# A change to a kernel

A Trainium2 kernel in raw Bass. Each change is traced through the code before it is run; then its result is given, and at the end why.

## The inputs

From the reference program:

~~~python
kernel_name = 'mk_vit_tower_cls_d2_tok_img768_r4_31c7b2'
~~~

The reference program's inputs, by name, type and shape:

~~~text
x: float32 [32, 3, 128, 128]
cls_tok: float32 [1, 1, 192]
L0_tok_a1_n1g: float32 [147]
L0_tok_a1_n1b: float32 [147]
L0_tok_a1_kqvw: float32 [147, 192]
L0_tok_a1_kqvb: float32 [192]
L0_tok_a1_projw: float32 [64, 64]
L0_tok_a1_projb: float32 [64]
L0_tok_a1_n2g: float32 [64]
L0_tok_a1_n2b: float32 [64]
L0_tok_a1_w1: float32 [64, 64]
L0_tok_a1_b1: float32 [64]
L0_tok_a1_w2: float32 [64, 64]
L0_tok_a1_b2: float32 [64]
L0_tok_a1_w: float32 [32, 64]
L0_tok_a2_n1g: float32 [576]
L0_tok_a2_n1b: float32 [576]
L0_tok_a2_kqvw: float32 [576, 192]
L0_tok_a2_kqvb: float32 [192]
L0_tok_a2_projw: float32 [64, 64]
L0_tok_a2_projb: float32 [64]
L0_tok_a2_n2g: float32 [64]
L0_tok_a2_n2b: float32 [64]
L0_tok_a2_w1: float32 [64, 64]
L0_tok_a2_b1: float32 [64]
L0_tok_a2_w2: float32 [64, 64]
L0_tok_a2_b2: float32 [64]
L0_tok_a2_w: float32 [32, 64]
L0_tok_proj_w: float32 [576, 192]
L0_tok_proj_b: float32 [192]
L0_attn_QW_w: float32 [192, 192]
L0_attn_QW_b: float32 [192]
L0_attn_KW_w: float32 [192, 192]
L0_attn_KW_b: float32 [192]
L0_attn_VW_w: float32 [192, 192]
L0_attn_VW_b: float32 [192]
L0_attn_OW_w: float32 [192, 192]
L0_attn_OW_b: float32 [192]
L0_ffn_ln1_g: float32 [192]
L0_ffn_ln1_b: float32 [192]
L0_ffn_qkv_w: float32 [576, 192]
L0_ffn_proj_w: float32 [192, 192]
L0_ffn_proj_b: float32 [192]
L0_ffn_ln2_g: float32 [192]
L0_ffn_ln2_b: float32 [192]
L0_ffn_gate_w: float32 [8, 192]
L0_ffn_gate_b: float32 [8]
L0_ffn_w1: float32 [8, 768, 192]
L0_ffn_b1: float32 [8, 768]
L0_ffn_w2: float32 [8, 192, 768]
L0_ffn_b2: float32 [8, 192]
L1_attn_A_w1: float32 [192, 384]
L1_attn_A_b1: float32 [384]
L1_attn_A_w2: float32 [384, 16]
L1_attn_A_b2: float32 [16]
L1_attn_B_w1: float32 [192, 384]
L1_attn_B_b1: float32 [384]
L1_attn_B_w2: float32 [384, 16]
L1_attn_B_b2: float32 [16]
L1_attn_C_w1: float32 [192, 384]
L1_attn_C_b1: float32 [384]
L1_attn_C_w2: float32 [384, 16]
L1_attn_C_b2: float32 [16]
L1_attn_d_w1: float32 [192, 192]
L1_attn_d_b1: float32 [192]
L1_attn_d_w2: float32 [192, 192]
L1_attn_d_b2: float32 [192]
L1_attn_D_param: float32 [192]
L1_attn_log_dt: float32 [192]
L1_ffn_Wg: float32 [8, 192]
L1_ffn_bg: float32 [8]
L1_ffn_W1: float32 [8, 469, 192]
L1_ffn_W2: float32 [8, 469, 192]
L1_ffn_W3: float32 [8, 192, 469]
~~~

## The kernel

This version passes the check below. Parts that the changes do not touch are left out, as marked.

~~~python
from contextlib import ExitStack
import concourse.bass as bass
from concourse import mybir
from concourse.alu_op_type import AluOpType as ALU
ACT = mybir.ActivationFunctionType
F32 = mybir.dt.float32
I32, U32 = mybir.dt.int32, mybir.dt.uint32
AX_X = mybir.AxisListType.X
PARTS = 128
BANK = 512
IMAGES, CHANNELS, SIDE = 32, 3, 128
EMB, FEATS = 64, 32
EPS = 1e-5
def dram(ap, offset, dims):
    return bass.AP(ap.tensor, offset, [list(d) for d in dims])
# ... lines 16 to 18 left out
def wait(eng, sem, n):
    if not isinstance(n, int) or n > 0:
        eng.wait_ge(sem, n)
class Stage:
    def __init__(self, nc, ctx, name):
        self.nc, self.ctx, self.name = nc, ctx, name
    def sbuf(self, name, shape, dtype=F32):
        return self.ctx.enter_context(self.nc.sbuf_tensor(f"{self.name}_{name}", shape, dtype))
    def psum(self):
        return self.ctx.enter_context(self.nc.psum_tensor(f"{self.name}_psum", [PARTS, 8 * BANK], F32))
    def sem(self, name):
        return self.nc.alloc_semaphore(name=f"{self.name}_{name}")
# ... lines 31 to 40 left out
        st = Stage(nc, ctx, "a2w")
        self.ident = st.sbuf("ident", [PARTS, PARTS])
# ... lines 43 to 47 left out
        self.b2, self.projb = st.sbuf("b2", [PARTS, EMB]), st.sbuf("projb", [PARTS, EMB])
        self.mask = st.sbuf("mask", [PARTS, 4])
        self.mhalf, self.epst = st.sbuf("mhalf", [PARTS, 4]), st.sbuf("eps", [PARTS, 4])
# ... lines 51 to 58 left out
        self.s_clear, self.s_w, self.s_raw, self.s_brow, self.s_gain, self.s_turn, self.s_wt, self.s_feat = (
            st.sem(n) for n in ("clear", "w", "raw", "brow", "gain", "turn", "wt", "feat"))
# ... lines 61 to 119 left out
        nc, two, three = self.nc, 2 * BANK, 3 * BANK
# ... lines 121 to 144 left out
        nc, two, three = self.nc, 2 * BANK, 3 * BANK
# ... lines 146 to 172 left out
def patches(nc, name, image, rows_c, dst, w, later):
    quads, tiles, steps = 2, 8, IMAGES
    KERN, MAIN, REM, SLOT = 147, 126, 21, 32
    COLS = 256
# ... lines 177 to 181 left out
    with ExitStack() as ctx:
        st = Stage(nc, ctx, name)
        ps = st.psum()
        ident = later.ident
        W = st.sbuf("W", [PARTS, COLS])
# ... lines 187 to 191 left out
        b2 = st.sbuf("b2", [PARTS, EMB])
        mhalf = st.sbuf("mhalf", [PARTS, 8])
        epst = st.sbuf("eps", [PARTS, 8])
        X = [st.sbuf(f"X{p}", [PARTS, 21, 35]) for p in range(2)]
        H = st.sbuf("H", [PARTS, tiles, MAIN])
        R = st.sbuf("R", [PARTS, tiles, SLOT])
        stats = st.sbuf("stats", [PARTS, tiles, 6])
        mv = st.sbuf("mv", [PARTS, tiles, 2])
        rstd = st.sbuf("rstd", [PARTS, tiles])
# ... lines 201 to 221 left out
            dve.wait_ge(s["stat"], tiles * (i + 1))
# ... lines 223 to 242 left out
        def copy(eng, i, p):
            eng.dma_start(dram(rows_c, i * IMG + 2 * LINE, [(SIDE, CHANNELS), (LINE, SIDE), (1, SIDE)]),
                          dram(image, i * (CHANNELS * SIDE * SIDE), [(SIDE * SIDE, CHANNELS), (SIDE, SIDE), (1, SIDE)])).then_inc(s["copied%d" % p], 16)
        def load(eng, i, p):
            wait(eng, s["norm"], i - 1)
            eng.sem_inc(s["load"], 1)
            eng.wait_ge(s["copied%d" % p], twice(16, i, p))
            eng.sem_inc(s["load"], 1)
            for ob, (x0, n) in enumerate(SPANS):
                eng.dma_start(X[p][32 * ob:32 * ob + 32, :, x0:x0 + n],
                              dram(rows_c, i * IMG + 32 * ob - 2 + x0, [(4 * LINE, 32), (SIDE, 21), (1, n)])).then_inc(s["x_in%d" % p], 16)
        with ExitStack() as ctx2:
# ... lines 255 to 272 left out
            WB = s2.sbuf("WB", [PARTS, 2 * FEATS])
# ... lines 274 to 278 left out
            NG, NW, NV = 2, 13, 10
# ... lines 280 to 306 left out
            def _(act):
                copy(act, 0, 0)
                act.wait_ge(s["edge"], 1)
                for end in (0, SIDE + 2):
                    act.dma_start(dram(rows_c, end * LINE, [(IMG, IMAGES), (1, 2 * LINE)]), zeros[:]).then_inc(s_pad, 16)
                copy(act, 1, 1)
                act.wait_ge(s_pad, 32)
                for i in range(EARLY):
                    act.wait_ge(s["edge"], i + 2)
                    load(act, i, i)
# ... lines 317 to 440 left out
        one = st.sbuf("one", [PARTS, FEATS])
        same = st.sbuf("same", [PARTS, 4, FEATS])
# ... lines 443 to 451 left out
        yT = st.sbuf("yT", [PARTS, tiles // 2, PARTS])
        G = st.sbuf("G", [PARTS, tiles // 2, PARTS])
# ... lines 454 to 473 left out
        block = ctx.enter_context(nc.Block())
# ... lines 475 to 484 left out
                sp.sem_inc(s["load"], 1)
# ... lines 486 to 528 left out
            nc.vector.tensor_copy(same[:], spread(one[:], 1, 4)).then_inc(s["same"], 1)
# ... lines 530 to 778 left out
DIM, SEQ, HALF = 192, 65, 96
TOKENS = IMAGES * SEQ
TILE, NTILE = 104, 20
def tokens(nc, later, dst, h0, cls, rows, known, ahead):
    tiles, steps, width = 4, IMAGES // 2, 577
    dim, main, COLS = 576, 512, 256
# ... lines 785 to 790 left out
        st = Stage(nc, ctx, "a2")
        ps = st.psum()
        ident, W, PW, projw1, w1, w2, b1, b2 = later.ident, later.W, later.PW, later.projw1, later.w1, later.w2, later.b1, later.b2
        projb, mask, mhalf, epst, X = later.projb, later.mask, later.mhalf, later.epst, later.X
# ... lines 795 to 797 left out
        stats = st.sbuf("stats", [PARTS, tiles, 2, 6])
        mv, rstd = pair("mv", [PARTS, tiles, 2]), pair("rstd", [PARTS, tiles])
# ... lines 800 to 812 left out
        yT, G = st.sbuf("yT", [PARTS, 2, PARTS]), st.sbuf("G", [PARTS, 2, PARTS])
# ... lines 814 to 822 left out
        PIECES, PER = 5, NTILE // 5
# ... lines 824 to 834 left out
        block = ctx.enter_context(nc.Block())
        @block.sync
        def _(sp):
            def load(i):
                if i >= 2:
                    sp.wait_ge(s["norm"], i - 1)
                    later.load_x(sp, i, range(IN_DMAS))
# ... lines 842 to 931 left out
                dve.wait_ge(s["stat"], tiles * (i + 1))
# ... lines 933 to 937 left out
            def normalise(i):
                dve.wait_ge(s["rstd1"], i + 1)
                wait(dve, s["t2"], i - 1)
                for j in range(tiles):
                    nc.vector.tensor_scalar(hN[i % 2][:, j, :], X[i % 2][:, j, 0:main], mv[i % 2][:, j, 0:1], rstd[i % 2][:, j:j + 1],
                                            ALU.subtract, ALU.mult)
                for j in range(tiles):
                    last = nc.vector.tensor_scalar(hR[i % 2][:, 2 * (j % 2) + j // 2, 0:EMB - 1], X[i % 2][:, j, main:dim - 1], mv[i % 2][:, j, 0:1],
                                                   rstd[i % 2][:, j:j + 1], ALU.subtract, ALU.mult)
                last.then_inc(s["norm"], 1)
# ... lines 948 to 1272 left out
        st = Stage(nc, ctx, name)
# ... lines 1274 to 1278 left out
        self.s_w = st.sem("w")
# ... lines 1280 to 1289 left out
        with self.nc.allow_non_contiguous_dma(reason="columns of biases and of the norm's gain and bias"):
# ... lines 1291 to 1302 left out
def attention(nc, name, raw, rows, known, stats, w, wts, second, fetch=None, ahead=None):
    HG = 6
    with ExitStack() as ctx:
        st = Stage(nc, ctx, name)
        ident = st.sbuf("ident", [PARTS, PARTS])
# ... lines 1308 to 1315 left out
        with ExitStack() as ctx2:
# ... lines 1317 to 1321 left out
            W = s2.sbuf("W", [PARTS, 2, 3 * PARTS + DIM])
# ... lines 1323 to 1328 left out
            COLS, NCH, WB, VAT = 416, 5, 4, 3 * PARTS
# ... lines 1330 to 1339 left out
            def _(sp):
                sp.dma_start(WO[HALF:HALF + 1, 1, :], dram(w["b"]["o"], 0, [(DIM, 1), (1, DIM)])).then_inc(s_w, 16)
                sp.dma_start(rawo[:], dram(*wts.weight("o", 0), [(DIM, HALF), (HALF * DIM, 2), (1, DIM)])).then_inc(s_w, 16)
                if fetch:
                    fetch(sp)
# ... lines 1345 to 1431 left out
            def _(act):
# ... lines 1433 to 1437 left out
                turned = ps[:, WB * BANK:(WB + 2) * BANK].rearrange("p (b k c) -> p b k c", k=2, c=PARTS)
# ... lines 1439 to 1511 left out
                def _(sp):
                    ahead(sp)
# ... lines 1514 to 1520 left out
                        nc.gpsimd.tensor_copy(pT[m % 2][:, :, :, MAIN], lateP[:, 2 * m * SLOTS:2 * (m + 1) * SLOTS].rearrange("p (n s) -> p s n", n=2)).then_inc(s["late"], 1)
# ... lines 1522 to 1645 left out
            def _(pe):
                for i in range(NTILE):
                    wait(pe, s_res, i - 7)
                    for kb in range(2):
                        last = nc.tensor.matmul(ps[0:TILE, (i % 8) * BANK:(i % 8) * BANK + DIM], oT[0:HALF + kb, kb, TILE * i:TILE * i + TILE],
                                                WO[0:HALF + kb, kb, :], start=(kb == 0), stop=(kb == 1))
                    last.then_inc(s_pr, 1)
            @block.vector
            def _(dve):
                for i in range(NTILE):
                    dve.wait_ge(s_pr, i + 1)
                    nc.vector.tensor_tensor(rows[:, i, :], ps[0:TILE, (i % 8) * BANK:(i % 8) * BANK + DIM], rows[:, i, :], ALU.add).then_inc(s_res, 1)
                    if i >= 1:
                        dve.wait_ge(s_res, i)
                        nc.vector.bn_stats(stats[:, i - 1, :], rows[:, i - 1, :])
                dve.wait_ge(s_res, NTILE)
                nc.vector.bn_stats(stats[:, NTILE - 1, :], rows[:, NTILE - 1, :])
STATE = 16
class NormedColumns:
    BANKS = 2
    PER = 4
    COPIES = 2 * (NTILE // PER)
    PIECES = [(0, 4), (4, 12), (12, 20)]
    def __init__(self, nc, st, ps, src, rows, xT, ident, xn, affine=None, raw=None, known=None, halves=True):
        self.nc, self.ps, self.src, self.rows, self.xT, self.ident, self.xn = nc, ps, src, rows, xT, ident, xn
        self.affine, self.raw = affine, raw
        self.known, self.halves = known, halves
        self.stats = st.sbuf("norm_stats", [TILE, NTILE, 6]) if known is None else None
        self.tmp = st.sbuf("norm_tmp", [TILE, 4, NTILE])
        self.rstd1 = st.sbuf("norm_rstd1", [TILE, NTILE]) if raw is not None else None
        self.rstd = st.sbuf("norm_rstd", [TILE, NTILE])
        self.mhalf = st.sbuf("norm_mhalf", [TILE, NTILE])
        self.gb = st.sbuf("norm_gb", [HALF, 2, 2])
        self.loaded, self.gains, self.ident_done, self.consts, self.stat, self.moment, self.root, self.normed, self.in_psum, self.turned = (
            st.sem("norm_" + n) for n in ("loaded", "gains", "ident", "consts", "stat", "moment", "root", "normed", "in_psum", "turned"))
    def load(self, sp):
        if self.src is not None:
            sp.dma_start(self.rows[:], dram(self.src, 0, [(DIM, TILE), (TILE * DIM, NTILE), (1, DIM)])).then_inc(self.loaded, 16)
        if self.affine:
            with self.nc.allow_non_contiguous_dma(reason="columns of the norm's gain and bias"):
                for n in range(2):
                    for kb in range(2):
                        sp.dma_start(self.gb[:, n, kb:kb + 1], dram(self.affine[n], HALF * kb, [(1, HALF), (1, 1)])).then_inc(self.gains, 16)
# ... lines 1689 to 1691 left out
    def ones(self, act, other=None):
        act.wait_ge(self.consts, 1)
        for to in (self.xT if self.halves else None, other):
            if to is not None:
                self.nc.scalar.mul(to[HALF:HALF + 1, :, :].rearrange("p a c -> p (a c)"), self.mhalf[HALF:HALF + 1, 0:1].broadcast_to([1, 2 * TOKENS]), -2.0)
    def roots(self, pool):
        pool.wait_ge(self.consts, 1)
        pool.wait_ge(self.moment, 7 if self.raw is None else 8)
        for n, out in ((2, self.rstd),) if self.raw is None else ((3, self.rstd), (2, self.rstd1)):
            for a, b in self.PIECES:
                self.nc.gpsimd.tensor_tensor(out[:, a:b], self.tmp[:, n, a:b], self.mhalf[:, a:b], ALU.pow).then_inc(self.root, 1)
    def normalise(self, dve, meanwhile=None):
        nc, tmp = self.nc, self.tmp
        frm = self.rows if self.raw is None else self.raw
        if self.src is not None:
            dve.wait_ge(self.loaded, 16)
        stats = self.known
        if stats is None:
            stats = self.stats
# ... lines 1711 to 1727 left out
    def turn(self, pe, then=None):
# ... lines 1729 to 1746 left out
    def copy(self, act, then=None):
        if self.affine:
            act.wait_ge(self.gains, 64)
        for n in range(self.COPIES):
            g, kb = n // 2, n % 2
            act.wait_ge(self.in_psum, n + 1)
# ... lines 1753 to 1755 left out
            if self.affine:
                self.nc.scalar.activation(out, got, ACT.Identity, scale=self.gb[:, 0, kb:kb + 1], bias=self.gb[:, 1, kb:kb + 1]).then_inc(self.turned, 1)
            else:
                last = self.nc.scalar.copy(out, got)
                if kb and not self.halves:
                    last = self.nc.scalar.copy(self.xT[EMB:PARTS, kb, self.PER * TILE * g:self.PER * TILE * (g + 1)], got)
                last.then_inc(self.turned, 1)
            if then and kb == 1 and g >= 1:
# ... lines 1764 to 1770 stand in the diff
    SPAN = SEQ + 1
    COLS = IMAGES * SPAN
    HCOLS = COLS // 2
    NCH = DIM // 8
    UNITS = 2 * NCH
    QUAD = 4 * SPAN
    CLAMP = -32.0
    OFF = 200.0
    NEWEST = 3
    def tokens(t):
        return t.rearrange("p (i c) -> p i c", c=SPAN)[:, :, 1:SPAN]
    with ExitStack() as ctx:
        st = Stage(nc, ctx, name)
        ident = st.sbuf("ident", [PARTS, PARTS])
        ST = st.sbuf("ST", [HALF + STATE, 2, COLS])
        EW = st.sbuf("EW", [HALF + STATE, NCH, PARTS])
# ... lines 1787 to 1794 stand in the diff
            W1 = s2.sbuf("W1", [HALF + 1, 2, 1344])
            W2 = s2.sbuf("W2", [PARTS, 3, 3, STATE])
            W2d = s2.sbuf("W2d", [HALF, 2, DIM])
            b2 = s2.sbuf("b2", [PARTS, 1])
            b2d = s2.sbuf("b2d", [HALF, 2])
            dt = s2.sbuf("dt", [HALF, 2])
            ldt = s2.sbuf("ldt", [HALF, 2])
            dtr = s2.sbuf("dtr", [HALF + STATE, DIM])
# ... lines 1803 to 1858 stand in the diff
                for kb in range(2):
# ... lines 1860 to 1872 stand in the diff
                dve.wait_ge(s_sel, 2)
                for q in range(4):
                    nc.vector.tensor_copy(SEL[:, q, 8 * q:8 * q + 8], R8[:]).then_inc(s_sel, 1)
                dve.wait_ge(s_dt, 1)
                nc.vector.tensor_scalar(dtr[HALF:HALF + STATE, :], dtr[HALF:HALF + STATE, :], -1.0, None, ALU.mult).then_inc(s_dtr, 1)
                dve.wait_ge(s_dtr, 1)
                nc.vector.tensor_tensor(EW[HALF:HALF + STATE, :, :].rearrange("p j (n r) -> p j n r", r=8),
# ... lines 1880 to 1886 stand in the diff
                dve.wait_ge(norm.turned, norm.COPIES)
                dve.wait_ge(s_edge, 4)
                dve.wait_ge(s_e2, NB2 * groups)
                for kb in range(2):
# ... lines 1891 to 1906 stand in the diff
                    for k in range(3):
                        for i, (_, slot, ft) in enumerate(slots):
                            last = nc.tensor.matmul(ps[32 * slot:32 * slot + STATE, 4 * BANK:4 * BANK + GROUP], W2[:, i, k, :], hid[g % 2][:, ft + k, :],
                                                    start=(k == 0), stop=(k == 2))
                            if k == 2:
                                last.then_inc(s_l2, 1)
                    for mb in range(2):
                        for kb in range(2):
                            last = nc.tensor.matmul(ps[0:HALF, (5 + mb) * BANK:(5 + mb) * BANK + GROUP], W2d[:, kb, HALF * mb:HALF * mb + HALF],
# ... lines 1916 to 1922 stand in the diff
                        for kb in range(2):
                            k = HALF + kb
                            last = nc.tensor.matmul(ps[0:rows_, (n % 4) * BANK:(n % 4) * BANK + GROUP], W1[0:k, kb, c0:c0 + rows_],
                                                    xT[0:k, kb, GROUP * g:GROUP * g + GROUP], start=(kb == 0), stop=(kb == 1))
                        last.then_inc(s_l1, 1)
                    if g >= 1:
                        layer2(g - 1)
# ... lines 1930 to 1941 stand in the diff
                        return t.rearrange("p (i c) -> p i c", c=SPAN)[:, 4 * g:4 * g + 4, 1:SPAN]
                    for i, (_, slot, _) in enumerate(slots):
                        p = slice(32 * slot, 32 * slot + STATE)
                        got = ps[p, 4 * BANK:4 * BANK + GROUP].rearrange("p (i c) -> p i c", c=SEQ)
                        if i < 2:
                            nc.scalar.activation(here(BC[p, :]), got, ACT.Identity, bias=b2[p, 0:1]).then_inc(s_e2, 1)
                        else:
                            nc.scalar.activation(ST[p].rearrange("p k (i c) -> p k i c", c=SPAN)[:, :, 4 * g:4 * g + 4, 1:SPAN], spread(got, 1, 2),
                                                 ACT.Abs, bias=b2[p, 0:1]).then_inc(s_e2, 1)
                    for mb in range(2):
                        act.wait_ge(s_l2, NL2 * g + 4 + mb)
                        nc.scalar.activation(ratio[:, mb, GROUP * g:GROUP * (g + 1)], ps[0:HALF, (5 + mb) * BANK:(5 + mb) * BANK + GROUP], ACT.Identity,
# ... lines 1954 to 1959 stand in the diff
                        if g >= 2 and ft == 0:
# ... lines 1961 to 1966 stand in the diff
                for kb in range(2):
                    act.wait_ge(s_cl, kb + 1)
                    nc.scalar.activation(ratio[:, kb, :], ratio[:, kb, :], ACT.Exp, scale=-1.0).then_inc(s_exp, 1)
                for kb in range(2):
                    act.wait_ge(s_exp, kb + 1)
                    nc.scalar.activation(tokens(ST[0:HALF, kb, :]), ratio[:, kb, :].rearrange("p (i c) -> p i c", c=SEQ), ACT.Ln, bias=1.0).then_inc(s_ln, 1)
        with ExitStack() as ctx2:
# ... lines 1974 to 1976 left out
            X = [s2.sbuf(f"X{p}", [PARTS, HCOLS]) for p in range(2)]
# ... lines 1978 to 1984 left out
            Y = [ps[:, (6 + p) * BANK:(6 + p) * BANK + QUAD] for p in range(2)]
            def unit(n):
                h, j = divmod(n, NCH)
                return h, j, slice(HCOLS * h, HCOLS * (h + 1))
            block = ctx2.enter_context(nc.Block())
            @block.sync
            def _(sp):
                def lay_out(e):
                    h, q = divmod(e, NCH // 4)
                    sp.wait_ge(s_ev, e + 1)
                    for g in range(4):
                        at = 4 * SEQ * (4 * h + g)
# ... lines 1997 to 2005 stand in the diff
                    lay_out(e)
# ... lines 2007 to 2023 stand in the diff
                inputs(0)
                for n in range(UNITS):
# ... lines 2026 to 2032 left out
            def _(act):
                def evacuate(e):
                    act.wait_ge(s_acc, 4 * (e + 1))
                    nc.scalar.copy(yS[:, e, :].rearrange("p (i c) -> p i c", c=SEQ), tokens(Y[e % 2])).then_inc(s_ev, 1)
                for n in range(UNITS):
                    act.wait_ge(s_e, n + 1)
                    nc.scalar.activation(E[n % 2], E[n % 2], ACT.Exp).then_inc(s_coef, 1)
                    if n % 4 == 2 and n >= 6:
                        evacuate((n - 6) // 4)
                evacuate(UNITS // 4 - 1)
# ... lines 2043 to 2064 left out
        with ExitStack() as ctx2:
            s2 = Stage(nc, ctx2, name + "_last")
            ps = s2.psum()
            s_t, s_res = s2.sem("t"), s2.sem("res")
            block = ctx2.enter_context(nc.Block())
            @block.tensor
            def _(pe):
                for i in range(NTILE):
# ... lines 2073 to 2079 stand in the diff
                for i in range(NTILE):
                    dve.wait_ge(s_t, i + 1)
                    nc.vector.tensor_tensor(rows[:, i, :], ps[0:TILE, (i % 8) * BANK:(i % 8) * BANK + DIM], rows[:, i, :], ALU.add).then_inc(s_res, 1)
                    if i >= 1:
                        dve.wait_ge(s_res, i)
                        nc.vector.bn_stats(stats[:, i - 1, :], rows[:, i - 1, :])
# ... lines 2086 to 2091 stand in the diff
        self.nc, self.w, self.depth = nc, w, depth
        self.hidden = 469 if gated else 768
        self.parts = 2 if gated else 1
# ... lines 2095 to 2098 left out
        self.s_in = [st.sem(f"in{p}") for p in range(depth)]
        self.ndma = self.parts * (2 if self.left else 1) + 1
    def load(self, eng, e):
        p, rest = e % self.depth, self.whole * PARTS
        for part in range(self.parts):
            frm = self.w["w1"][part]
            eng.dma_start(self.first[p][:, part, 0:self.whole, :],
                          dram(frm, e * (self.hidden * DIM), [(DIM, PARTS), (PARTS * DIM, self.whole), (1, DIM)])).then_inc(self.s_in[p], 16)
            if self.left:
                eng.dma_start(self.first[p][0:self.left, part, self.whole, :], dram(frm, e * (self.hidden * DIM) + rest * DIM, [(DIM, self.left), (1, DIM)])).then_inc(self.s_in[p], 16)
# ... lines 2109 to 2115 stand in the diff
    hidden = 469 if gated else 768
    fts = [(c, min(PARTS, hidden - c)) for c in range(0, hidden, PARTS)]
# ... lines 2118 to 2130 stand in the diff
        BIAS = hidden + third
        W1 = st.sbuf("W1", [PARTS, EXPERTS, 2 * cut] if gated else [PARTS, EXPERTS, BIAS + nft])
        W1r = st.sbuf("W1r", [PARTS, EXPERTS, cut]) if gated else None
        W2 = st.sbuf("W2", [PARTS, nft, EXPERTS, DIM])
        B2 = None if gated else st.sbuf("B2", [PARTS, EXPERTS, DIM])
        with ExitStack() as ctx2:
            s2 = Stage(nc, ctx2, name + "_route")
            xT = s2.sbuf("xT", [TILE, 2, TOKENS])
            xn = s2.sbuf("xn", [TILE, NTILE, DIM])
# ... lines 2140 to 2158 left out
            ones = s2.sbuf("ones", [TILE, TILE])
# ... lines 2160 to 2180 left out
            s_g, s_keep, s_zero, s_gt, s_gts, s_lg, s_cst, s_v, s_oh, s_rank, s_slot, s_exp, s_inv, s_up = (
# ... lines 2182 to 2410 left out
        with ExitStack() as ctx2:
# ... lines 2412 to 2414 left out
            X = [s2.sbuf(f"X{p}", [PARTS, XW]) for p in range(RING)]
# ... lines 2416 to 2418 left out
            G = None if direct else s2.sbuf("G", [PARTS, hidden])
            act_out = s2.sbuf("act_out", [PARTS, hidden]) if gated else G
            Y = [s2.sbuf(f"Y{p}", [PARTS, DIM]) for p in range(2)]
# ... lines 2422 to 2425 left out
            s_gb, s_xt, s_xts, s_xu, s_l1, s_g1, s_g2, s_gt, s_gts, s_l2, s_y = (
# ... lines 2427 to 2429 left out
            def turned(kb):
                return ps[:, PARTS * kb:PARTS * kb + PARTS]
# ... lines 2432 to 2470 left out
                def _(sp):
                    def body(t, n):
                        if live(t):
                            wait(sp, s_l1, 2 * (t - RING + 1))
                            e = expert(sp, t)
                            sp.dma_start(mine[n][:], W1r[:, bass.ds(e, 1), :].rearrange("p a c -> p (a c)")).then_inc(s_mine[n], 16)
                    schedule(sp, body)
# ... lines 2478 to 2503 left out
            def _(pe):
                def turn(t, n):
# ... lines 2506 to 2611 left out
            def _(dve):
                if not gated:
                    dve.wait_ge(s_gb, 64)
                def columns(t, p):
# ... lines 2616 to 2635 left out
                def body(t, n):
# ... lines 2637 to 2640 left out
                    if live(m) and not direct:
                        dve.wait_ge(s_gt, t)
                        wait(dve, s_l2, m - 1)
# ... lines 2644 to 2651 left out
                    if live(t) and gated:
                        dve.wait_ge(s_l1, 2 * t + 2)
                        dve.wait_ge(s_g1, t + 1)
# ... lines 2655 to 2689 stand in the diff
    def under(prefix, names):
        return {n: a[prefix + n] for n in names}
    xrows = scratch("xrows", [IMAGES, SIDE + 4, CHANNELS, SIDE])
# ... lines 2693 to 2695 left out
    gains = scratch("gains", [DIM, IMAGES * (SEQ + 1)])
    bandc = scratch("bandc", [2 * STATE, IMAGES * (SEQ + 1)])
    xs = scratch("xs", [TOKENS + 1, 2 * DIM])
    ys = scratch("ys", [8192, DIM])
    performer_names = ("n1g", "n1b", "kqvw", "kqvb", "projw", "projb", "n2g", "n2b", "w1", "b1", "w2", "b2", "w")
    ssm_names = [m + s for m in "ABCd" for s in ("_w1", "_b1", "_w2", "_b2")] + ["D_param", "log_dt"]
    first = {"w": {c: (a["L0_attn_" + c.upper() + "W_w"], 0) for c in "qkvo"}, "b": {c: a["L0_attn_" + c.upper() + "W_b"] for c in "qkvo"}}
    second = {"w": {c: (a["L0_ffn_qkv_w"], DIM * i) for i, c in enumerate("qkv")}, "b": {"o": a["L0_ffn_proj_b"]},
              "lng": a["L0_ffn_ln1_g"], "lnb": a["L0_ffn_ln1_b"]}
    second["w"]["o"] = (a["L0_ffn_proj_w"], 0)
    moe = {"gate_w": a["L0_ffn_gate_w"], "gate_b": a["L0_ffn_gate_b"], "w1": [a["L0_ffn_w1"]], "b1": a["L0_ffn_b1"],
# ... lines 2707 to 2713 stand in the diff
            def fetch(sp):
                for e in range(early.depth):
                    early.load(sp, e)
            with nc.cleanup_on_exit(), ExitStack() as ctx2:
                atw = AttentionWeights(nc, ctx2, "atw", first, False)
                with nc.cleanup_on_exit(), ExitStack() as ctx3:
                    later = Later(nc, ctx3, t1, under("L0_tok_a2_", performer_names), a["L0_tok_proj_w"], a["L0_tok_proj_b"])
                    with nc.cleanup_on_exit():
                        patches(nc, "a1", a["x"], xrows, t1, under("L0_tok_a1_", performer_names), later)
                    with nc.cleanup_on_exit():
                        tokens(nc, later, t2, h0, a["cls_tok"], h_a, stats_b, atw.load)
                with nc.cleanup_on_exit():
                    attention(nc, "at", None, h_a, stats_b, stats_a, first, atw, False, fetch, faw.load)
# ... lines 2727 to 2742 stand in the diff
    from concourse.bass_utils import run_bass_kernel_spmd
    nc = bacc.Bacc("TRN2", target_bir_lowering=False, num_devices=1)
# ... lines 2745 to 2749 left out
~~~

## The check

Each version is built for the chip and then run in the instruction-level simulator with its race detector on. The run must end, and the outputs must be finite and agree with the reference within bounds. A version can fail by a data race, a semaphore race, a deadlock, NaN or inf, wrong values, a read of memory that it has not written, or a refusal by the build. The simulator fills memory that was never written with NaN and refuses most reads of bytes that still belong to an earlier tile.

## Change 1, to the kernel above

~~~diff
--- before.py
+++ after.py
@@ -1764,7 +1764,7 @@
                 then(g - 1)
         if then:
             then(self.COPIES // 2 - 1)
-def state_space(nc, name, rows, known, stats, gains, bandc, w, fetch):
+def state_space(nc, name, rows, score, ys, known, stats, gains, bandc, w, fetch):
     GROUP = 4 * SEQ
     groups = TOKENS // GROUP
     NL1 = 11
@@ -1787,8 +1787,21 @@
         SEL = st.sbuf("SEL", [PARTS, 4, 32])
         brep = st.sbuf("brep", [PARTS, COLS])
         crep = st.sbuf("crep", [PARTS, COLS])
-        yT = st.sbuf("yT", [HALF, 2, TOKENS])
-        s_rep = st.sem("rep")
+        yT = st.sbuf("yT", [TILE, 2, TOKENS])
+        BC = st.sbuf("BC", [32 + STATE, COLS])
+        G = st.sbuf("G", [HALF, 2, COLS])
+        s_rep = [st.sem(f"rep{h}") for h in range(2)]
+        s_band = [st.sem(f"band{h}") for h in range(2)]
+        s_gw = [[st.sem(f"gw{h}{kb}") for kb in range(2)] for h in range(2)]
+        def send_band(sp, h):
+            for i in range(2):
+                sp.dma_start(dram(bandc, i * STATE * COLS + HCOLS * h, [(COLS, STATE), (1, HCOLS)]),
+                             BC[32 * i:32 * i + STATE, HCOLS * h:HCOLS * (h + 1)]).then_inc(s_band[h], 16)
+        def fetch_band(sp, h):
+            sp.wait_ge(s_band[h], 32)
+            for i, rep in enumerate((brep, crep)):
+                sp.dma_start(rep[:, HCOLS * h:HCOLS * (h + 1)],
+                             dram(bandc, i * STATE * COLS + HCOLS * h, [(COLS, STATE), (0, 8), (1, HCOLS)])).then_inc(s_rep[h], 16)
         with ExitStack() as ctx2:
             s2 = Stage(nc, ctx2, name + "_mlp")
             xT = s2.sbuf("xT", [HALF + 1, 2, TOKENS])
@@ -1803,56 +1816,55 @@
             Db = s2.sbuf("Db", [TILE, DIM])
             R8 = s2.sbuf("R8", [PARTS, 8])
             hid = [s2.sbuf(f"hid{p}", [PARTS, NL1, GROUP]) for p in range(2)]
-            BC = s2.sbuf("BC", [32 + STATE, COLS])
-            ratio = s2.sbuf("ratio", [HALF, 2, TOKENS])
-            G = s2.sbuf("G", [HALF, 2, COLS])
+            wide = s2.sbuf("wide", [TILE, 2, TOKENS])
+            ratio = wide[0:HALF]
             xn = s2.sbuf("xn", [TILE, NTILE, DIM])
             ps = s2.psum()
             norm = NormedColumns(nc, s2, ps, None, rows, xT, ident, xn, known=known)
-            s_w, s_l1, s_act, s_l2, s_e2, s_sc, s_dt, s_c, s_edge, s_one, s_dtr, s_sel, s_exp, s_cl, s_ln, s_gain, s_skip = (
-                s2.sem(n) for n in ("w", "l1", "act", "l2", "e2", "sc", "dt", "c", "edge", "one", "dtr", "sel", "exp", "cl", "ln", "gain", "skip"))
+            PER, PIECES = norm.PER, NTILE // norm.PER
+            Yg = [t[:].rearrange("p k c -> p (k c)")[:, 0:NTILE * DIM].rearrange("p (i d) -> p i d", d=DIM) for t in (yT, wide)]
+            s_ga = [[s2.sem(f"ga{k}{q}") for q in range(PIECES)] for k in range(len(score))]
+            s_sum, s_stat, s_row = s2.sem("sum"), s2.sem("stat"), s2.sem("row")
+            s_w, s_l1, s_act, s_l2, s_e2, s_dt, s_edge, s_one, s_dtr, s_sel, s_exp, s_cl, s_ln, s_gain, s_skip = (
+                s2.sem(n) for n in ("w", "l1", "act", "l2", "e2", "dt", "edge", "one", "dtr", "sel", "exp", "cl", "ln", "gain", "skip"))
             block = ctx2.enter_context(nc.Block())
-            NB2, NL2 = 5, 5
+            NB2, NL2, NW = 5, 5, 19
+            TURNS = {(GROUP_, ft): 2 * q + kb for q, GROUP_ in ((1, 0), (2, 2), (3, 3), (4, 5)) for kb, ft in ((0, 7), (1, 10))}
+            def columns_of(g):
+                return 2 * ((GROUP * (g + 1) - 1) // (PER * TILE) + 1)
+            def turned(n):
+                return ps[0:HALF, 7 * BANK:7 * BANK + PER * TILE]
             slots = (("B", 0, 3), ("C", 1, 6), ("A", 3, 0))
             @block.sync
             def _(sp):
-                ctx2.enter_context(nc.allow_non_contiguous_dma(reason="columns of biases"))
-                norm.load(sp)
-                n = 0
-                c = 0
-                for m in "ABCd":
-                    wide = DIM if m == "d" else 2 * DIM
-                    sp.dma_start(W1[0:HALF, :, c:c + wide], dram(w[m + "_w1"], 0, [(wide, HALF), (HALF * wide, 2), (1, wide)])).then_inc(s_w, 16)
-                    sp.dma_start(W1[HALF:HALF + 1, 1, c:c + wide], dram(w[m + "_b1"], 0, [(wide, 1), (1, wide)])).then_inc(s_w, 16)
-                    c += wide
-                    n += 2
-                for i, (m, slot, _) in enumerate(slots):
-                    sp.dma_start(W2[:, i, :, :], dram(w[m + "_w2"], 0, [(STATE, PARTS), (PARTS * STATE, 3), (1, STATE)])).then_inc(s_w, 16)
-                    sp.dma_start(b2[32 * slot:32 * slot + STATE, :], dram(w[m + "_b2"], 0, [(1, STATE), (1, 1)])).then_inc(s_w, 16)
-                    n += 2
-                sp.dma_start(W2d[:], dram(w["d_w2"], 0, [(DIM, HALF), (HALF * DIM, 2), (1, DIM)])).then_inc(s_w, 16)
-                for to, frm in ((b2d, "d_b2"), (ldt, "log_dt")):
-                    sp.dma_start(to[:].unsqueeze(2), dram(w[frm], 0, [(1, HALF), (HALF, 2), (1, 1)])).then_inc(s_w, 16)
-                sp.dma_start(dtr[HALF:HALF + STATE, :], dram(w["log_dt"], 0, [(0, STATE), (1, DIM)])).then_inc(s_w, 16)
-                sp.dma_start(Db[:], dram(w["D_param"], 0, [(0, TILE), (1, DIM)])).then_inc(s_w, 16)
-                n += 5
+                for q in range(PIECES):
+                    for k in range(len(score)):
+                        sp.dma_start(Yg[k][:, PER * q:PER * q + PER, :],
+                                     dram(ys, (ROWS * k + 1 + TILE * PER * q) * DIM, [(DIM, TILE), (TILE * DIM, PER), (1, DIM)])).then_inc(s_ga[k][q], 16)
                 fetch(sp)
-                sp.wait_ge(s_w, 16 * n)
-                sp.sem_inc(s_c, 1)
+                sp.wait_ge(s_e2, NB2 * groups // 2)
+                send_band(sp, 0)
+                fetch_band(sp, 0)
                 sp.wait_ge(s_e2, NB2 * groups)
-                for i in range(2):
-                    sp.dma_start(dram(bandc, i * STATE * COLS, [(COLS, STATE), (1, COLS)]), BC[32 * i:32 * i + STATE, :]).then_inc(s_sc, 16)
-                sp.wait_ge(s_sc, 32)
-                for i, rep in enumerate((brep, crep)):
-                    sp.dma_start(rep[:], dram(bandc, i * STATE * COLS, [(COLS, STATE), (0, 8), (1, COLS)])).then_inc(s_rep, 16)
+                send_band(sp, 1)
                 for kb in range(2):
-                    sp.wait_ge(s_gain, kb + 1)
-                    sp.dma_start(dram(gains, kb * HALF * COLS, [(COLS, HALF), (1, COLS)]), G[:, kb, :]).then_inc(s_sc, 16)
-                sp.wait_ge(s_sc, 64)
+                    for h in range(2):
+                        sp.wait_ge(s_gain, 2 * kb + h + 1)
+                        sp.dma_start(dram(gains, kb * HALF * COLS + HCOLS * h, [(COLS, HALF), (1, HCOLS)]),
+                                     G[:, kb, HCOLS * h:HCOLS * (h + 1)]).then_inc(s_gw[h][kb], 16)
             @block.gpsimd
             def _(pool):
                 norm.constants(pool)
-                norm.roots(pool)
+                nc.gpsimd.memset(xT[HALF:HALF + 1, :, :], 1.0).then_inc(s_row, 1)
+                nc.gpsimd.memset(G[:].rearrange("p k (i c) -> p k i c", c=SPAN)[:, :, :, 0:1], 0.0).then_inc(s_edge, 1)
+                nc.gpsimd.memset(ST[0:HALF].rearrange("p k (i c) -> p k i c", c=SPAN)[:, :, :, 0:1], OFF).then_inc(s_edge, 1)
+                nc.gpsimd.memset(ST[HALF:HALF + STATE].rearrange("p k (i c) -> p k i c", c=SPAN)[:, :, :, 0:1], 0.0).then_inc(s_edge, 1)
+                nc.gpsimd.memset(BC[:].rearrange("p (i c) -> p i c", c=SPAN)[:, :, 0:1], 0.0).then_inc(s_edge, 1)
+                pool.wait_ge(norm.consts, 1)
+                for q in range(PIECES):
+                    pool.wait_ge(norm.moment, 7 * (q + 1))
+                    nc.gpsimd.tensor_tensor(norm.rstd[:, PER * q:PER * q + PER], norm.tmp[:, 2, PER * q:PER * q + PER],
+                                            norm.mhalf[:, PER * q:PER * q + PER], ALU.pow).then_inc(norm.root, 1)
                 pool.wait_ge(norm.normed, NTILE)
                 nc.gpsimd.memset(EW[0:HALF, :, :], 0.0).then_inc(s_one, 1)
                 pool.wait_ge(s_one, 1)
@@ -1860,13 +1872,30 @@
                     hot = EW[0:HALF, NCH // 2 * kb:NCH // 2 * (kb + 1), :].rearrange("p j (n r) -> p j n r", r=8)
                     nc.gpsimd.affine_select(out=hot, in_=hot, compare_op=ALU.not_equal, fill=-1.0, base=0,
                                             pattern=[[-8, NCH // 2], [0, STATE], [-1, 8]], channel_multiplier=1).then_inc(s_one, 1)
-                nc.gpsimd.memset(G[:].rearrange("p k (i c) -> p k i c", c=SPAN)[:, :, :, 0:1], 0.0).then_inc(s_edge, 1)
-                nc.gpsimd.memset(ST[0:HALF].rearrange("p k (i c) -> p k i c", c=SPAN)[:, :, :, 0:1], OFF).then_inc(s_edge, 1)
-                nc.gpsimd.memset(ST[HALF:HALF + STATE].rearrange("p k (i c) -> p k i c", c=SPAN)[:, :, :, 0:1], 0.0).then_inc(s_edge, 1)
-                nc.gpsimd.memset(BC[:].rearrange("p (i c) -> p i c", c=SPAN)[:, :, 0:1], 0.0).then_inc(s_edge, 1)
             @block.vector
             def _(dve):
-                norm.normalise(dve)
+                def add_results(q):
+                    for k in range(len(score)):
+                        dve.wait_ge(s_ga[k][q], 16)
+                        wait(dve, s_sum, PER * (2 * q + k))
+                        for i in range(PER * q, PER * q + PER):
+                            nc.vector.scalar_tensor_tensor(rows[:, i, :], Yg[k][:, i, :], score[k][:, i:i + 1], rows[:, i, :], ALU.mult, ALU.add).then_inc(s_sum, 1)
+                    dve.wait_ge(s_sum, 2 * PER * (q + 1))
+                    for i in range(PER * q, PER * q + PER):
+                        nc.vector.bn_stats(known[:, i, :], rows[:, i, :]).then_inc(s_stat, 1)
+                    dve.wait_ge(s_stat, PER * (q + 1))
+                    moments(nc, dve, known[:, PER * q:PER * q + PER, :], [norm.tmp[:, n, PER * q:PER * q + PER] for n in range(3)], norm.moment, 7 * q)
+                def normalise(q):
+                    dve.wait_ge(norm.root, q + 1)
+                    for i in range(PER * q, PER * q + PER):
+                        nc.vector.tensor_scalar(xn[:, i, :], rows[:, i, :], norm.tmp[:, 0, i:i + 1], norm.rstd[:, i:i + 1], ALU.subtract, ALU.mult).then_inc(norm.normed, 1)
+                add_results(0)
+                normalise(0)
+                for q in range(1, PIECES):
+                    add_results(q)
+                    if q > 1:
+                        normalise(q - 1)
+                normalise(PIECES - 1)
                 dve.wait_ge(norm.ident_done, 2)
                 nc.vector.memset(SEL[:], 0.0).then_inc(s_sel, 1)
                 nc.vector.reduce_sum(R8[:], ident[:].rearrange("p (n r) -> p r n", r=8), axis=AX_X).then_inc(s_sel, 1)
@@ -1880,7 +1909,7 @@
                                         spread(dtr[HALF:HALF + STATE, :].rearrange("p (j r) -> p j r", r=8), 2, STATE),
                                         spread(spread(ident[HALF:HALF + STATE, HALF:HALF + STATE], 1, NCH), 3, 8), ALU.mult).then_inc(s_dtr, 1)
                 dve.wait_ge(norm.in_psum, norm.COPIES)
-                dve.wait_ge(s_c, 1)
+                dve.wait_ge(s_w, 16 * NW)
                 nc.vector.tensor_tensor(xn[:], xn[:], spread(Db[:], 1, NTILE), ALU.mult).then_inc(s_skip, 1)
                 dve.wait_ge(s_skip, 1)
                 nc.vector.tensor_tensor(rows[:], rows[:], xn[:], ALU.add).then_inc(s_skip, 1)
@@ -1891,16 +1920,28 @@
                     nc.vector.tensor_scalar(ratio[:, kb, :], ratio[:, kb, :], CLAMP, None, ALU.max).then_inc(s_cl, 1)
                 for kb in range(2):
                     dve.wait_ge(s_exp, kb + 1)
-                    nc.vector.scalar_tensor_tensor(tokens(G[:, kb, :]), ratio[:, kb, :].rearrange("p (i c) -> p i c", c=SEQ), dt[:, kb:kb + 1],
-                                                   xT[0:HALF, kb, :].rearrange("p (i c) -> p i c", c=SEQ), ALU.mult, ALU.mult).then_inc(s_gain, 1)
+                    for h in range(2):
+                        t = slice(TOKENS // 2 * h, TOKENS // 2 * (h + 1))
+                        nc.vector.scalar_tensor_tensor(tokens(G[:, kb, HCOLS * h:HCOLS * (h + 1)]), ratio[:, kb, t].rearrange("p (i c) -> p i c", c=SEQ),
+                                                       dt[:, kb:kb + 1], xT[0:HALF, kb, t].rearrange("p (i c) -> p i c", c=SEQ),
+                                                       ALU.mult, ALU.mult).then_inc(s_gain, 1)
             def l1(ft):
                 return (PARTS * ft, PARTS) if ft < 9 else (9 * PARTS + HALF * (ft - 9), HALF)
             @block.tensor
             def _(pe):
+                def turn(n):
+                    q, kb = n // 2, n % 2
+                    wait(pe, norm.turned, n)
+                    for j in range(PER):
+                        tile = PER * q + j
+                        pe.wait_ge(norm.normed, tile + 1)
+                        last = nc.tensor.transpose(turned(n)[:, TILE * j:TILE * j + TILE], xn[:, tile, HALF * kb:HALF * kb + HALF], ident[0:TILE, 0:TILE])
+                    last.then_inc(norm.in_psum, 1)
                 pe.wait_ge(norm.ident_done, 2)
-                norm.turn(pe)
-                pe.wait_ge(norm.turned, norm.COPIES)
-                pe.wait_ge(s_c, 1)
+                for n in range(2):
+                    turn(n)
+                pe.wait_ge(s_w, 16 * NW)
+                pe.wait_ge(s_row, 1)
                 def layer2(g):
                     pe.wait_ge(s_act, NL1 * (g + 1))
                     wait(pe, s_e2, NB2 * g)
@@ -1916,7 +1957,10 @@
                                                     hid[g % 2][0:HALF, 9 + kb, :], start=(kb == 0), stop=(kb == 1))
                         last.then_inc(s_l2, 1)
                 for g in range(groups):
+                    pe.wait_ge(norm.turned, columns_of(g))
                     for ft in range(NL1):
+                        if (g, ft) in TURNS:
+                            turn(TURNS[g, ft])
                         c0, rows_ = l1(ft)
                         n = NL1 * g + ft
                         wait(pe, s_act, n - 3)
@@ -1930,12 +1974,31 @@
                 layer2(groups - 1)
             @block.scalar
             def _(act):
-                norm.ones(act)
-                norm.copy(act)
-                act.wait_ge(s_c, 1)
+                ctx2.enter_context(nc.allow_non_contiguous_dma(reason="columns of biases"))
+                c = 0
+                for m in "ABCd":
+                    wide = DIM if m == "d" else 2 * DIM
+                    act.dma_start(W1[0:HALF, :, c:c + wide], dram(w[m + "_w1"], 0, [(wide, HALF), (HALF * wide, 2), (1, wide)])).then_inc(s_w, 16)
+                    act.dma_start(W1[HALF:HALF + 1, 1, c:c + wide], dram(w[m + "_b1"], 0, [(wide, 1), (1, wide)])).then_inc(s_w, 16)
+                    c += wide
+                for i, (m, slot, _) in enumerate(slots):
+                    act.dma_start(W2[:, i, :, :], dram(w[m + "_w2"], 0, [(STATE, PARTS), (PARTS * STATE, 3), (1, STATE)])).then_inc(s_w, 16)
+                    act.dma_start(b2[32 * slot:32 * slot + STATE, :], dram(w[m + "_b2"], 0, [(1, STATE), (1, 1)])).then_inc(s_w, 16)
+                act.dma_start(W2d[:], dram(w["d_w2"], 0, [(DIM, HALF), (HALF * DIM, 2), (1, DIM)])).then_inc(s_w, 16)
+                for to, frm in ((b2d, "d_b2"), (ldt, "log_dt")):
+                    act.dma_start(to[:].unsqueeze(2), dram(w[frm], 0, [(1, HALF), (HALF, 2), (1, 1)])).then_inc(s_w, 16)
+                act.dma_start(dtr[HALF:HALF + STATE, :], dram(w["log_dt"], 0, [(0, STATE), (1, DIM)])).then_inc(s_w, 16)
+                act.dma_start(Db[:], dram(w["D_param"], 0, [(0, TILE), (1, DIM)])).then_inc(s_w, 16)
+                def columns(n):
+                    q, kb = n // 2, n % 2
+                    act.wait_ge(norm.in_psum, n + 1)
+                    nc.scalar.copy(xT[0:HALF, kb, PER * TILE * q:PER * TILE * (q + 1)], turned(n)).then_inc(norm.turned, 1)
+                act.wait_ge(s_w, 16 * NW)
                 nc.scalar.activation(dt[:], ldt[:], ACT.Exp)
                 nc.scalar.activation(dtr[HALF:HALF + STATE, :], dtr[HALF:HALF + STATE, :], ACT.Exp).then_inc(s_dt, 1)
                 act.wait_ge(s_edge, 4)
+                for n in range(2):
+                    columns(n)
                 def evacuate2(g):
                     act.wait_ge(s_l2, NL2 * g + 3)
                     def here(t):
@@ -1954,6 +2017,8 @@
                                              bias=b2d[:, mb:mb + 1]).then_inc(s_e2, 1)
                 for g in range(groups):
                     for ft in range(NL1):
+                        if (g, ft) in TURNS:
+                            columns(TURNS[g, ft])
                         _, rows_ = l1(ft)
                         n = NL1 * g + ft
                         act.wait_ge(s_l1, n + 1)
@@ -1961,6 +2026,8 @@
                             act.wait_ge(s_l2, NL2 * (g - 1))
                         nc.scalar.activation(hid[g % 2][0:rows_, ft, :], ps[0:rows_, (n % 4) * BANK:(n % 4) * BANK + GROUP],
                                              ACT.Silu).then_inc(s_act, 1)
+                    if g == 1:
+                        act.wait_ge(s_sum, 2 * NTILE)
                     if g >= 1:
                         evacuate2(g - 1)
                 evacuate2(groups - 1)
@@ -1997,9 +2064,13 @@
                         sp.dma_start(yT[32 * (q % 3):32 * (q % 3) + 32, q // 3, at:at + 4 * SEQ], yS[32 * g:32 * g + 32, e, :]).then_inc(s_lay, 16)
                 for n in range(UNITS):
                     h, j, _ = unit(n)
+                    if j % (NCH // 2) == 0:
+                        sp.wait_ge(s_gw[h][j // (NCH // 2)], 16)
                     wait(sp, s_x, n - NEWEST + 1)
                     sp.sem_inc(s_ld, 1)
                     sp.dma_start(grep[n % NEWEST][:], dram(gains, 8 * j * COLS + HCOLS * h, [(0, STATE), (COLS, 8), (1, HCOLS)])).then_inc(s_gr[n % NEWEST], 16)
+                    if n == NEWEST:
+                        fetch_band(sp, 1)
                     if n % 4 == 1 and n >= 9:
                         lay_out((n - 9) // 4)
                 for e in range(UNITS // 4 - 2, UNITS // 4):
@@ -2007,17 +2078,19 @@
                 sp.wait_ge(s_lay, 16 * UNITS)
             @block.gpsimd
             def _(pool):
-                pool.wait_ge(s_rep, 32)
                 for n in range(UNITS):
-                    _, _, cols = unit(n)
+                    h, j, cols = unit(n)
+                    if j == 0:
+                        pool.wait_ge(s_rep[h], 32)
                     pool.wait_ge(s_scan, n + 1)
                     wait(pool, s_acc, n - 1)
                     nc.gpsimd.tensor_tensor(prod[n % 2][:], S[n % 2][:], crep[:, cols], ALU.mult).then_inc(s_prod, 1)
             @block.vector
             def _(dve):
-                dve.wait_ge(s_rep, 32)
                 def inputs(n):
-                    _, _, cols = unit(n)
+                    h, j, cols = unit(n)
+                    if j == 0:
+                        dve.wait_ge(s_rep[h], 32)
                     dve.wait_ge(s_gr[n % NEWEST], 16 * (n // NEWEST + 1))
                     wait(dve, s_scan, n - 1)
                     nc.vector.tensor_tensor(X[n % 2][:], grep[n % NEWEST][:], brep[:, cols], ALU.mult).then_inc(s_x, 1)
@@ -2073,7 +2146,7 @@
                     wait(pe, s_res, i - 7)
                     for kb in range(2):
                         c = (i % 8) * BANK + HALF * kb
-                        last = nc.tensor.transpose(ps[0:TILE, c:c + HALF], yT[:, kb, TILE * i:TILE * i + TILE], ident[0:HALF, 0:HALF])
+                        last = nc.tensor.transpose(ps[0:TILE, c:c + HALF], yT[0:HALF, kb, TILE * i:TILE * i + TILE], ident[0:HALF, 0:HALF])
                     last.then_inc(s_t, 1)
             @block.vector
             def _(dve):
@@ -2086,6 +2159,7 @@
                 dve.wait_ge(s_res, NTILE)
                 nc.vector.bn_stats(stats[:, NTILE - 1, :], rows[:, NTILE - 1, :])
 EXPERTS = 8
+ROWS = 4096
 class RawExperts:
     def __init__(self, nc, ctx, name, w, gated, depth):
         st = Stage(nc, ctx, name)
@@ -2109,7 +2183,7 @@
         eng.dma_start(self.second[p][:], dram(self.w["w2"], e * (self.hidden * DIM), [(self.hidden, HALF), (HALF * self.hidden, 2), (1, self.hidden)])).then_inc(self.s_in[p], 16)
     def arrived(self, eng, e):
         eng.wait_ge(self.s_in[e % self.depth], 16 * self.ndma * (e // self.depth + 1))
-def experts(nc, name, rows, base, h_out, known, stats, xs, ys, w, gated, early):
+def experts(nc, name, rows, base, h_out, known, score, xs, ys, w, gated, early):
     slots = 1 if gated else 2
     ntiles = (slots * TOKENS + PARTS - 1) // PARTS + EXPERTS - 1
     ntiles += ntiles % 2
@@ -2118,13 +2192,11 @@
     nft = len(fts)
     cut = hidden if gated else 384
     direct = not gated
-    ROWS = 4096
     XW = 2 * DIM if gated else DIM
     with ExitStack() as ctx:
         st = Stage(nc, ctx, name)
         source = st.sbuf("source", [PARTS, ntiles], U32)
         target = st.sbuf("target", [PARTS, ntiles], U32)
-        score = [st.sbuf(f"score{k}", [TILE, NTILE]) for k in range(slots)]
         texp = st.sbuf("texp", [1, ntiles], I32)
         ident = st.sbuf("ident", [PARTS, PARTS])
         third = hidden // 2
@@ -2655,35 +2727,6 @@
                         wait(dve, s_gt, t)
                         nc.vector.tensor_tensor(G[:], act_out[:], hid(1), ALU.mult).then_inc(s_g2, 1)
                 schedule(dve, body)
-        if gated:
-            return
-        with ExitStack() as ctx2:
-            s2 = Stage(nc, ctx2, name + "_sum")
-            Yg = [s2.sbuf(f"Y{k}", [TILE, NTILE, DIM]) for k in range(slots)]
-            PIECES = 5
-            per = NTILE // PIECES
-            s_ga = [[s2.sem(f"ga{k}{i}") for i in range(PIECES)] for k in range(slots)]
-            s_v = s2.sem("v")
-            block = ctx2.enter_context(nc.Block())
-            @block.sync
-            def _(sp):
-                for q in range(PIECES):
-                    for k in range(slots):
-                        sp.dma_start(Yg[k][:, per * q:per * q + per, :],
-                                     dram(ys, (ROWS * k + 1 + TILE * per * q) * DIM, [(DIM, TILE), (TILE * DIM, per), (1, DIM)])).then_inc(s_ga[k][q], 16)
-            @block.vector
-            def _(dve):
-                n = 0
-                for q in range(PIECES):
-                    for k in range(slots):
-                        dve.wait_ge(s_ga[k][q], 16)
-                        wait(dve, s_v, n)
-                        for i in range(per * q, per * q + per):
-                            nc.vector.scalar_tensor_tensor(rows[:, i, :], Yg[k][:, i, :], score[k][:, i:i + 1], rows[:, i, :], ALU.mult, ALU.add).then_inc(s_v, 1)
-                            n += 1
-                    dve.wait_ge(s_v, n)
-                    for i in range(per * q, per * q + per):
-                        nc.vector.bn_stats(stats[:, i, :], rows[:, i, :])
 def tower(nc, a, out):
     def scratch(name, shape):
         return nc.dram_tensor(name, shape, F32, kind="Internal").ap()
@@ -2707,7 +2750,8 @@
            "w2": a["L0_ffn_w2"], "b2": a["L0_ffn_b2"], "lng": a["L0_ffn_ln2_g"], "lnb": a["L0_ffn_ln2_b"]}
     glu = {"gate_w": a["L1_ffn_Wg"], "gate_b": a["L1_ffn_bg"], "w1": [a["L1_ffn_W1"], a["L1_ffn_W2"]], "w2": a["L1_ffn_W3"]}
     with nc.sbuf_tensor("stats_a", [TILE, NTILE, 6], F32) as stats_a, nc.sbuf_tensor("stats_b", [TILE, NTILE, 6], F32) as stats_b, \
-            nc.sbuf_tensor("h_b", [TILE, NTILE, DIM], F32) as h_b:
+            nc.sbuf_tensor("h_b", [TILE, NTILE, DIM], F32) as h_b, nc.sbuf_tensor("score_a", [TILE, NTILE], F32) as score_a, \
+            nc.sbuf_tensor("score_b", [TILE, NTILE], F32) as score_b:
         with nc.sbuf_tensor("h_a", [TILE, NTILE, DIM], F32) as h_a, nc.cleanup_on_exit(), ExitStack() as ctx:
             faw = AttentionWeights(nc, ctx, "faw", second, True)
             early = RawExperts(nc, ctx, "moe_raw", moe, False, 2)
@@ -2727,16 +2771,16 @@
             with nc.cleanup_on_exit():
                 attention(nc, "fa", h_a, h_b, stats_a, stats_b, second, faw, True)
             with nc.cleanup_on_exit():
-                experts(nc, "moe", h_b, h_a, None, stats_b, stats_a, xs, ys, moe, False, early)
+                experts(nc, "moe", h_b, h_a, None, stats_b, (score_a, score_b), xs, ys, moe, False, early)
         with nc.cleanup_on_exit(), ExitStack() as ctx:
             late = RawExperts(nc, ctx, "glu_raw", glu, True, 2)
             def fetch_late(sp):
                 for e in range(late.depth):
                     late.load(sp, e)
             with nc.cleanup_on_exit():
-                state_space(nc, "ssm", h_b, stats_a, stats_b, gains, bandc, under("L1_attn_", ssm_names), fetch_late)
+                state_space(nc, "ssm", h_b, (score_a, score_b), ys, stats_a, stats_b, gains, bandc, under("L1_attn_", ssm_names), fetch_late)
             with nc.cleanup_on_exit():
-                experts(nc, "glu", h_b, None, out, stats_b, None, xs, ys, glu, True, late)
+                experts(nc, "glu", h_b, None, out, stats_b, (score_a,), xs, ys, glu, True, late)
 def kernel(**inputs):
     import numpy as np
     from concourse import bacc
~~~

### Trace

1. Hunks in order.
- Signature: `state_space` gains `score`, `ys`.
- `yT` grows to 104 partitions; `BC`, `G` move to the outer stage; new `s_rep[h]`, `s_band[h]`, `s_gw[h][kb]`, `send_band`, `fetch_band`.
- `wide` backs `ratio`; `Yg` aliases `yT` and `wide`; new `s_ga`, `s_sum`, `s_stat`, `s_row`, `NW = 19`, `TURNS`, bank 7. SP loads `ys` and sends halves; pool sets the ones row and roots per piece.
- Edge memsets move earlier; DVE gets `add_results`, `normalise`.
- `s_c` becomes `s_w >= 304`.
- `G` is written per half; PE gets `turn`.
- PE group loop waits `columns_of(g)`.
- Weight DMAs move to ACT; `columns`.
- ACT `TURNS`; `s_sum` wait at g = 1.
- Scan block: `s_gw`, `fetch_band(sp, 1)`, `s_rep[h]` waits.
- Last transposes read `yT[0:HALF]`; `ROWS` is global.
- `experts` loses its sum block; `score_a`, `score_b` live in `tower`.

2. Shapes. `Yg` takes 20·192 = 3840 of 2·2080 = 4160 columns on 104 partitions. `turned(n)` is 4·104 = 416 fp32 columns, inside bank 7; the layers use banks 0–3, 4, 5, 6. The name `wide` reassigned in the ACT function is local to it. The new pool operands (`xT` at partition 96, `norm.rstd`, `tmp`, `mhalf`) are all SBUF, so GpSimd never touches PSUM.

3. Is `s_w` counted right? ACT issues 8 (W1, biases) + 6 (W2, b2) + 1 + 2 + 1 + 1 = 19 DMAs, 304 in all. ACT, PE and DVE each wait for `16 * NW` = 304. The Trainium skill (DMA: Bandwidth & Descriptors) warns that a partial count on a shared semaphore can pass early; here only the full total is waited for. `s_band[h]` and `s_rep[h]` wait for 32 from two DMAs; `s_ga` and `s_gw` for 16 from one. The removed `norm.load` issued nothing, as `src` and `affine` are None.

4. The moved sum. The `ys` offsets are those of the removed block. q = 0: k = 0 has no `s_sum` wait, k = 1 waits 4, `bn_stats` waits 8, `moments` follows `s_stat >= 4`. q = 2: waits 16, 20, 24. q = 4: 32, 36, 40. Each read-modify-write of `rows[:, i]` follows the completion of the one before. The removed block's `s_ga` and `s_v` waits reappear as `s_ga` and `s_sum`. `known` is `stats_a`, now written here before its read. `score_a`, `score_b` are handed to the moe call, whose writing lines are left out; the glu call is handed `score_a` as well.

5. Moments and roots. The body of `moments` is left out. The count agrees with `roots`, which waits `moment >= 7` for one pass: pool waits 7, 14, … 35 and raises `root` to q + 1. `normalise(q)` waits `root >= q + 1`, which orders its reads of `tmp[:, 0]` and `rstd`. DVE order is add 0, norm 0, add 1, add 2, norm 1, add 3, norm 2, add 4, norm 3, norm 4, so `normed` counts tiles 0–19 in tile order, each piece on its own `tmp` columns. `mhalf` is read after `consts >= 1`.

6. Does PE find the `xT` columns it needs? `columns_of(g)` for g = 0…7: 259, 519, 779, 1039, 1299, 1559, 1819, 2079 divided by 416 give 2, 4, 4, 6, 8, 8, 10, 10. Turns 0, 1 come first; 2, 3 in g = 0; 4, 5 in g = 2; 6, 7 in g = 3; 8, 9 in g = 5. So 4 is available before g = 1, 6 before g = 3, 8 before g = 4, 10 before g = 6. The ones row replaces `norm.ones`, and `pe.wait_ge(s_row, 1)` precedes the matmul that reads partition 96.

7. Bank 7 holds one buffer: can a transpose meet ACT's copy? `turn(n)` opens with `wait(pe, norm.turned, n)`, so copy n − 1 is complete; `columns(n)` waits `in_psum >= n + 1`, raised on the last transpose. The Trainium skill (TensorE: Matmul & The Clock Gate) states that matmuls finish in program order, so that increment covers all four.

8. A cycle? `turn(1)` needs `columns(0)`, which needs `s_w`, `s_edge >= 4` (now early on pool, waiting on no other engine) and `in_psum >= 1`. `turn(2)` at (0, 7) needs `normed` 8, given by DVE with pool and SP's `ys` loads, which wait for nothing. ACT's `columns(2)` at (0, 7) waits for that turn, which PE reaches after ft = 6, needing `s_act >= 3`. At (0, 10) `turn(3)` needs `turned >= 3`, given at (0, 7). At (5, 10) `turn(9)` needs `normed` 20 and `turned` 9, both upstream. DVE's wait `in_psum >= 10` comes after `s_sum` reaches 40, so ACT's wait at g = 1 is met. No wait points back.

9. Aliases. `ratio` is first written in `evacuate2(0)`, called at g = 1 just after `act.wait_ge(s_sum, 2 * NTILE)`; all loads and reads of `Yg[1]` are then complete. `yT` is next written by `lay_out` in the scan block, which waits `s_ev`; its six q values fill partitions 0–95 of both halves, exactly what the last transposes read. `xn` is scaled only after `in_psum >= 10`, and `rows += xn` follows `s_skip`.

10. Band halves. `HCOLS` = 1056 = 16 images = groups 0–3; `s_e2 >= 5·8 // 2` = 20 marks four evacuations by ACT, which waited `s_edge >= 4` for the edge columns. Later ACT writes to `BC` start at column 1057, outside the half being sent. `fetch_band(0)` reads `bandc` after `s_band[0] >= 32`; `send_band(1)` writes the other columns after `s_e2 >= 40`. `fetch_band(1)` runs at n = 3, and pool and DVE wait `s_rep[1]` at n = 24.

11. Gains. DVE raises `s_gain` in order (kb, h) = 1, 2, 3, 4, matching `2 * kb + h + 1`; 1040 tokens are 16 images of 65, and 1056 columns are 16 of 66. The closing `s_sc` wait is gone, so these stores outlive the block. `G` and `s_gw` belong to the outer stage, and SP waits at n = 0, 12, 24, 36 for `s_gw[0][0]`, `[0][1]`, `[1][0]`, `[1][1]`; unit j reads rows 8j…8j + 7, in half j // 12. `BC` is likewise outer and its send is awaited through `s_band[1]`.

12. Space. Bytes per partition in the mlp phase are as before apart from 160 B of scores; the scan phase carries 25,344 B more but drops `xT`, `xn`, `hid`, `wide`, which are larger. Totals for earlier stages cannot be formed.

13. No fault follows from the printed lines; the open item is the unseen `moments`. The riskiest new access is ACT's write of `ratio` over `Yg[1]`, closed by `act.wait_ge(s_sum, 2 * NTILE)`, followed by the `gains` stores crossing the block edge, closed by `sp.wait_ge(s_gw[h][j // (NCH // 2)], 16)`. The version should pass.

Verdict before the run: it passes the check (chance of passing: 82 in 100).

### Result

The version failed with a data race.

~~~text
RaceCondition: Serialization hazard (Pool instruction with Q7 core 6 writing SBUF partitions 96-111 then Pool instruction with Q7 core 0 writing SBUF partitions 96-111): the earlier instruction is Pool instruction #568 and engine Pool is only synchronized with Pool instructions through #566 when the current instruction issues; two Q7 cores both reading, or both writing, the same 16 SBUF partitions at the same time can corrupt data and hang the Pool engine (seen on trn2 hardware). Make the Pool engine wait for the earlier instruction's completion before it issues the current one.
Earlier instruction:
I-13404 :  PL Memset out=[dt.float32@ssm_mlp_norm_mhalf_set:[[20, 104], [1, 20]]] mode=Const constant=3204448256  update:S[ssm_mlp_norm_consts]++1
Current instruction:
I-13405 :  PL Memset out=[dt.float32@ssm_mlp_xT_set+399360:[[4160, 1], [1, 4160]]] mode=Const constant=1065353216  update:S[ssm_mlp_row]++1
~~~

## Trying a fix

The earlier instruction, Pool #568, sets `norm_mhalf` on partitions 0-103, so core 6 writes 96-103. The current one sets the ones row of `xT` at partition 96; cores count from the operand's start, so core 0 writes there. The change placed this memset directly after `norm.constants(pool)`, with no wait for `norm.consts`. The same slip follows: the `ST[HALF:HALF + STATE]` edge memset, moved ahead of the roots, puts core 0 on 96-111, and the `norm.rstd` power puts core 6 on 96-103. `norm.moment` comes from DVE and orders neither. A repair can use Pool's own completion waits at both changes of core: `norm.consts` before the ones row, then `s_row` and all four `s_edge` counts before the powers. The early memsets can stay.

~~~diff
--- before.py
+++ after.py
@@ -1856,4 +1856,5 @@
             def _(pool):
                 norm.constants(pool)
+                pool.wait_ge(norm.consts, 1)
                 nc.gpsimd.memset(xT[HALF:HALF + 1, :, :], 1.0).then_inc(s_row, 1)
                 nc.gpsimd.memset(G[:].rearrange("p k (i c) -> p k i c", c=SPAN)[:, :, :, 0:1], 0.0).then_inc(s_edge, 1)
@@ -1861,5 +1862,6 @@
                 nc.gpsimd.memset(ST[HALF:HALF + STATE].rearrange("p k (i c) -> p k i c", c=SPAN)[:, :, :, 0:1], 0.0).then_inc(s_edge, 1)
                 nc.gpsimd.memset(BC[:].rearrange("p (i c) -> p i c", c=SPAN)[:, :, 0:1], 0.0).then_inc(s_edge, 1)
-                pool.wait_ge(norm.consts, 1)
+                pool.wait_ge(s_row, 1)
+                pool.wait_ge(s_edge, 4)
                 for q in range(PIECES):
                     pool.wait_ge(norm.moment, 7 * (q + 1))
~~~

`norm.consts` completes the `mhalf` memset before core 0 touches partition 96, and it still precedes the powers. `s_row` at 1 and `s_edge` at 4 complete every early memset before core 6 writes `rstd`. All these counts come from earlier Pool instructions, so no cycle arises, and no space is added. The remaining risk is a fault that this one hid, chiefly in the unseen `moments` or in the aliased buffers; a pass is the likelier outcome. Chance of passing: 79 in 100.

The patched version passed the check.

The pass confirms that these waits suffice in the simulator; the patched version was not run on a chip. The cure is real: both pairs get completion waits. No run tested the second hunk alone. "All four `s_edge` counts" is more than the rule asks: the `BC` memset covers partitions 0–47, where its cores match those of the powers. The early memsets stay. ACT could write the ones row instead, but the `ST` memset and the powers would still need their wait.

## Why change 1 failed

Two Q7 cores may not both write, or both read, one 16-partition group at once, even in different tensors. The message states this rule, with corruption and hangs on trn2. The Trainium skill (GPSIMD Engine Reference) agrees that consecutive Pool instructions are no barrier. In the passing kernel ACT wrote the ones row in `norm.ones`, and the `ST` edge memset stood behind `pool.wait_ge(norm.normed, NTILE)`, so DVE's results had already waited for the powers.

The trace in hindsight. Step 5 checks one Pool pair, the read of `mhalf` after `consts >= 1`; no step examined Pool writes against neighbouring Pool writes. Step 6 says "The ones row replaces `norm.ones`, and `pe.wait_ge(s_row, 1)` precedes the matmul", which checks only the reader. Step 2 says that the new pool operands "are all SBUF", which rules out only a PSUM access. Both statements are true, but neither asks whether back-to-back Pool writes to different tensors need a wait.

The printed code showed the risk: in the failing version the only `pool.wait_ge(norm.consts, 1)` in this block stands after all five memsets. Step 8 noted that the edge memsets moved early but asked only about deadlock.

Step 13's "No fault follows from the printed lines" is false. The counts in steps 3, 4, 6, 10 and 12 hold on recount.

To carry over. When a write moves onto GpSimd, or GpSimd instructions are reordered, list the start partition and span of each one's operands. Where the operands of two Pool instructions start at different partitions, so that different cores serve a 16-partition group that they share, and both read or both write there, look for a completion wait between them, even if the tensors differ. The same wait is needed where one reads what a different core wrote in the other.
